# A change to a kernel

A Trainium2 kernel in raw Bass. Each change is traced through the code before it is run; then its result is given, and at the end why.

## The inputs

The reference program's inputs, by name, type and shape:

~~~text
x: float32 [16, 64, 128]
ctx_2048: float32 [16, 64, 256]
mask_BxS2_ik0: int32 [16, 64]
L0_attn_WQ_w: float32 [128, 128]
L0_attn_WQ_b: float32 [128]
L0_attn_WK_w: float32 [128, 128]
L0_attn_WK_b: float32 [128]
L0_attn_WV_w: float32 [128, 128]
L0_attn_WV_b: float32 [128]
L0_attn_Wo_w: float32 [128, 128]
L0_attn_Wo_b: float32 [128]
L0_xattn_w_qkv: float32 [384, 128]
L0_xattn_w_proj: float32 [128, 128]
L0_xattn_b_proj: float32 [128]
L0_ffn_moe_router: float32 [128, 8]
L0_ffn_moe_w13: float32 [8, 128, 512]
L0_ffn_moe_w2: float32 [8, 256, 128]
L1_attn_in_proj_w: float32 [512, 128]
L1_attn_conv_w: float32 [256, 1, 4]
L1_attn_conv_b: float32 [256]
L1_attn_x_proj_w: float32 [96, 256]
L1_attn_dt_head_w: float32 [256, 64]
L1_attn_dt_head_b: float32 [256]
L1_attn_out_proj_w: float32 [128, 256]
L1_attn_D: float32 [256]
L1_xattn_b: float32 [1]
L1_ffn_ln1_w: float32 [128]
L1_ffn_ln1_b: float32 [128]
L1_ffn_w_qkv: float32 [128, 384]
L1_ffn_w_proj: float32 [128, 128]
L1_ffn_ln2_w: float32 [128]
L1_ffn_ln2_b: float32 [128]
L1_ffn_gate_w: float32 [128, 8]
L1_ffn_gate_b: float32 [8]
L1_ffn_w1: float32 [8, 128, 512]
L1_ffn_w2: float32 [8, 512, 128]
~~~

## The kernel

This version passes the check below. Parts that the changes do not touch are left out, as marked.

~~~python
from contextlib import ExitStack
import concourse.bass as bass
from concourse import mybir
ALU = mybir.AluOpType
ACT = mybir.ActivationFunctionType
AX = mybir.AxisListType
F32 = mybir.dt.float32
BF16 = mybir.dt.bfloat16
I32 = mybir.dt.int32
P = 128
EPS = 1e-5
NEG = -1e30
STREAMS = (0, 1)
DVE_STEPS = 134
LAYER_NORMS = 8
CTX_LOADS = 7 * 16
CONST_COLS = {"ident": 128, "causal": 64, "cos": 4, "sin": 4, "nsin": 4, "mask8": 8, "mask4": 4,
              "rank": 8, "select": 32, "ones": 128}
CONST_AT = {}
_at = 0
for _name, _n in CONST_COLS.items():
    CONST_AT[_name] = _at
    _at += _n
N_CONST = _at
PER_TILE = {
    "xT_psum": 7, "xT_ready": 7,
    "qkv_psum": 3, "rope_done": 1, "qkT_psum": 1, "qT_ready": 3, "kmask_ready": 3, "v_ready": 3,
    "ctxT_psum": 1, "ctxT_ready": 1, "ctx_used": 1, "ctx_values_ready": 1, "ctx_prepared": 1,
    "scores_psum": 5, "scores_shifted": 5, "probs_ready": 5, "probsT_psum": 5, "probsT_ready": 5,
    "heads_psum": 4, "heads_ready": 4, "headsT_psum": 3, "headsT_ready": 3, "projected": 3,
    "residual_biased": 3,
    "variance_ready": 8, "rstd_ready": 8, "normed": 8,
    "router_psum": 2, "top_diff": 1, "top_exp": 1, "logits_read": 2,
    "up_psum": 16, "act_ready": 16, "hidden_ready": 8, "down_psum": 16, "expert_added": 16,
    "in_psum": 1, "xpad_ready": 1, "conv_done": 1, "conv_silu": 1, "xdbl_psum": 1, "dt_low_ready": 1,
    "k_squared": 1, "dt_psum": 1, "tanh_ready": 1, "ksum_psum": 1, "kq_ready": 1, "kq_mid": 1, "kq_mid_copied": 1, "kq_split": 1,
    "kq_bc_psum": 4, "kq_bc_ready": 4, "xgain_ready": 1, "drive_ready": 2,
    "decay_raw": 2, "decay_ready": 2, "state_used": 2, "y_summed": 2, "y_ready": 1, "ssm_projected": 1,
}
ONCE = ["x_loaded0", "x_loaded1", "ctx_loaded0", "ctx_loaded1", "out_stored", "result_free", "weights_loaded", "expert_loaded", "late_loaded", "wT_psum", "wT_copied", "prepared_act", "prepared_dve",
        "prepared_pool", "dve_step", "cleared"]
def post_norm_decoder(nc, a, consts, out):
    B, S, D = a["x"].shape
    PAIRS = B * S // P // 2
    E = 8
    NH = 16
    DSTATE, DTR, DIN = 16, 64, 256
    with ExitStack() as ctx:
        def sb(name, shape, dt=F32):
            return ctx.enter_context(nc.sbuf_tensor(name, shape, dt))
        def two(name, shape, dt=F32):
            return [sb(f"{name}{s}", shape, dt) for s in STREAMS]
        sem = {n: ctx.enter_context(nc.semaphore(n)) for n in [*PER_TILE, *ONCE]}
        wide = [ctx.enter_context(nc.psum_tensor(f"wide{s}", [P, 2, 512], F32)) for s in STREAMS]
        misc = [ctx.enter_context(nc.psum_tensor(f"misc{s}", [P, 2, 512], F32)) for s in STREAMS]
# ... lines 56 to 74 left out
        b_v = sb("b_v", [P, P])
        b_o = sb("b_o", [P, 2, P])
        ln_w = sb("ln_w", [P, 2, P])
        ln_b = sb("ln_b", [P, 2, P])
        gate_b = sb("gate_b", [P, E])
        mask_b = sb("mask_b", [P, 1])
        conv_w = sb("conv_w", [P, 2, 4])
        conv_b = sb("conv_b", [P, 2])
        dt_b = sb("dt_b", [P, 2])
        dt_bh = sb("dt_bh", [P, 2])
        skip_d = sb("skip_d", [P, 2])
        minus_half = sb("minus_half", [P, 1])
        X = two("X", [P, LAYER_NORMS + 1, P])
        XT = two("XT", [P, P])
        QK = two("QK", [P, 2 * P])
        QT = two("QT", [P, P])
        KC = two("KC", [P, 4, P])
        CTX = two("CTX", [P, 2 * P])
        CTXT = two("CTXT", [P, P])
        CV = two("CV", [P, 2, P])
# ... lines 95 to 97 left out
        PADI = two("PADI", [P, 64], I32)
        PAD = two("PAD", [P, 64])
        MX = two("MX", [P, NH])
        RC = two("RC", [P, NH])
        OH = two("OH", [P, P])
        OT = two("OT", [P, P])
        XB = two("XB", [P, P])
        R = two("R", [P, P])
        ST = two("ST", [P, 6])
        MV = two("MV", [P, 2])
        VE = two("VE", [P, 1])
        RS = two("RS", [P, 1])
        LG = two("LG", [P, 8, E])
        SM = two("SM", [P, 12])
        G = two("G", [P, E])
        XP = two("XP", [P, 2, 2, 67])
        XC = two("XC", [P, 2, P])
        XS = two("XS", [P, 2, P])
        ZS = two("ZS", [P, 2, P])
        DTL = two("DTL", [DTR, P])
        KKS = two("KKS", [32, P])
        RES = two("RES", [32, P])
        KQ = two("KQ", [32, P])
        KMID = two("KMID", [32, P], BF16)
        SPL = two("SPL", [96, P], BF16)
        TG = XC
        U = two("U", [P, 2, P])
        XU = two("XU", [P, 2, P])
        Y = two("Y", [P, 2, P])
        KB = two("KB", [P, DSTATE, P])
        KKB = two("KKB", [P, DSTATE, P])
        QB = two("QB", [P, DSTATE, P])
        DEC = two("DEC", [P, 2 * DSTATE, 64])
        DRV = two("DRV", [P, DSTATE, P])
        def part(buffers, first, last):
            return [t[:, first:last, :].rearrange("p a b -> p (a b)") for t in buffers]
        PR = part(KKB, 0, 8)
        PT = [t[:, 8:16, :] for t in KKB]
        KM = [t[:, 0:8, :] for t in DRV]
        KX = [t.rearrange("p (h b a k) -> p h b a k", h=8, b=2, a=2) for t in part(QB, 0, 16)]
        HT = [t.rearrange("p (e c t) -> p e c t", e=2, c=4) for t in part(KB, 0, 8)]
        ACTV = [t.rearrange("p (e f) -> p e f", e=2) for t in part(KB, 8, 12)]
        RA = part(KB, 12, 14)
        RB = part(KB, 14, 16)
        raw = [t[:, j, :] for t in (KB[0], KB[1]) for j in range(16)]
        def const(name, parts=P):
            return cst[0:parts, CONST_AT[name]:CONST_AT[name] + CONST_COLS[name]]
        ident = const("ident")
# ... lines 146 to 148 left out
        def value(pair):
            def at(name, k, s):
                n = PER_TILE[name]
                return pair * (2 * n) + (2 * k + s + 1)
            return at
        def wait_apart(engine, *waits):
            waits = [(sem[name], engine.to_reg(value)) for name, value in waits]
            engine.wait_ge(sem["prepared_dve"], 1)
            for semaphore, value in waits:
                engine.wait_ge(semaphore, value)
# ... lines 159 to 164 left out
        def _(sp):
            early_count = []
            def early(dst, src, slow=False):
                early_count.append(dst)
                sp.dma_start(dst, src, allow_slow_non_contiguous=slow).then_inc(sem["weights_loaded"], 16)
            def columns(name):
                return a[name].rearrange("(c p) -> p c", p=P)
            def load_tiles(pair):
                for s in STREAMS:
                    n = pair * 2 + s
                    sp.dma_start(X[s][:, 0, :], x_tiles[n]).then_inc(sem[f"x_loaded{s}"], 16)
                    sp.dma_start(CTX[s][:, :], ctx_tiles[n]).then_inc(sem[f"ctx_loaded{s}"], 16)
                    for b in range(2):
                        for half in range(2):
                            sp.dma_start(CV[s][half * 64:half * 64 + 64, b, :],
                                         ctx_rows[n * 2 + b][:, P:2 * P]).then_inc(sem[f"ctx_loaded{s}"], 16)
                        sp.dma_start(PADI[s][b * 64:b * 64 + 64, :],
                                     a["mask_BxS2_ik0"][n * 2 + b].partition_broadcast(64)
                                     ).then_inc(sem[f"ctx_loaded{s}"], 16)
# ... lines 184 to 221 left out
            def store_tiles(pair):
                at = value(pair)
                for s in STREAMS:
                    sp.wait_ge(sem["normed"], at("normed", 7, s))
                    sp.dma_start(out_tiles[pair * 2 + s], X[s][:, LAYER_NORMS, :]).then_inc(sem["out_stored"], 16)
            with sp.Fori(0, PAIRS - 1) as pair:
                at = value(pair)
                sp.wait_ge(sem["normed"], at("normed", 0, 1))
                sp.wait_ge(sem["ctx_used"], at("ctx_used", 0, 1))
                sp.wait_ge(sem["ctx_values_ready"], at("ctx_values_ready", 0, 1))
# ... lines 232 to 238 left out
        def _(pool):
            nc.gpsimd.memset(minus_half[:, :], -0.5).then_inc(sem["prepared_pool"], 1)
            pool.wait_ge(sem["prepared_pool"], 1)
            pool.wait_ge(sem["weights_loaded"], N_EARLY * 16)
            pool.wait_ge(sem["prepared_dve"], 1)
            with pool.Fori(0, PAIRS) as pair:
                at = value(pair)
                def rstd(n):
                    for s in STREAMS:
                        pool.wait_ge(sem["variance_ready"], at("variance_ready", n, s))
                        nc.gpsimd.tensor_tensor(RS[s][:, :], VE[s][:, :], minus_half[:, :], ALU.pow
                                                ).then_inc(sem["rstd_ready"], 1)
                for s in STREAMS:
                    pool.wait_ge(sem[f"x_loaded{s}"], (pair + 1) * 16)
                    nc.gpsimd.tensor_tensor(XB[s][:, :], X[s][:, 0, :], b_o[:, 0, :], ALU.add
                                            ).then_inc(sem["residual_biased"], 1)
                for s in STREAMS:
                    pool.wait_ge(sem[f"ctx_loaded{s}"], (pair + 1) * CTX_LOADS)
                    pool.wait_ge(sem["ctxT_ready"], at("ctxT_ready", 0, s))
                    keys = CTXT[s][:, :].rearrange("p (b k) -> p b k", b=2).unsqueeze(1)
                    nc.gpsimd.tensor_tensor(KX[s][:, :, :, 0, :], keys.broadcast_to([P, 8, 2, 64]),
# ... lines 260 to 266 left out
                for s in STREAMS:
                    wait_apart(pool, ("ctx_used", at("ctx_used", 0, s)))
                    nc.gpsimd.tensor_scalar(PAD[s][:, :], PAD[s][:, :], mask_b[:, 0:1], None, ALU.add
                                            ).then_inc(sem["ctx_prepared"], 1)
                rstd(0)
                for s in STREAMS:
                    pool.wait_ge(sem["normed"], at("normed", 0, s))
                    nc.gpsimd.tensor_tensor(XB[s][:, :], X[s][:, 1, :], b_o[:, 1, :], ALU.add
                                            ).then_inc(sem["residual_biased"], 1)
                rstd(1)
                rstd(2)
                for c in range(2):
                    for s in STREAMS:
                        if c == 0:
                            pool.wait_ge(sem["kq_bc_ready"], at("kq_bc_ready", 3, s))
                            pool.wait_ge(sem["xgain_ready"], at("xgain_ready", 0, s))
                        else:
                            pool.wait_ge(sem["y_summed"], at("y_summed", 0, s))
                        nc.gpsimd.tensor_tensor(DRV[s][:, :, :], KB[s][:, :, :],
                                                XU[s][:, c, :].unsqueeze(1).broadcast_to([P, DSTATE, P]),
                                                ALU.mult).then_inc(sem["drive_ready"], 1)
                for n in range(3, 7):
                    rstd(n)
                for s in STREAMS:
                    pool.wait_ge(sem["normed"], at("normed", 6, s))
                    nc.gpsimd.tensor_tensor(XB[s][:, :], R[s][:, :], X[s][:, 5, :], ALU.add
                                            ).then_inc(sem["residual_biased"], 1)
                rstd(7)
        @block.scalar
        def _(act):
            act.wait_ge(sem["weights_loaded"], N_EARLY * 16)
            nc.scalar.copy(ident_b[:, :], ident)
            nc.scalar.copy(causal_b[:, :], const("causal"))
            nc.scalar.mul(dt_bh[:, :], dt_b[:, :], 0.5)
            nc.scalar.copy(select_b[:, :], const("select", 96)).then_inc(sem["prepared_act"], 1)
            with act.Fori(0, PAIRS) as pair:
                at = value(pair)
                def x_transposed(i):
                    for s in STREAMS:
                        act.wait_ge(sem["xT_psum"], at("xT_psum", i, s))
                        nc.scalar.copy(XT[s][:, :], misc[s][:, 0, 0:P]).then_inc(sem["xT_ready"], 1)
                def softmax(k, n, scale):
                    for s in STREAMS:
                        act.wait_ge(sem["scores_shifted"], at("scores_shifted", k, s))
                        nc.scalar.activation(PR[s][:, 0:n], PR[s][:, 0:n], ACT.Exp, scale=scale
                                             ).then_inc(sem["probs_ready"], 1)
                    for s in STREAMS:
                        act.wait_ge(sem["probsT_psum"], at("probsT_psum", k, s))
                        nc.scalar.copy(PT[s][:, 0:n // P, :].rearrange("p a b -> p (a b)"),
                                       wide[s][:, :, :].rearrange("p a b -> p (a b)")[:, 0:n]
                                       ).then_inc(sem["probsT_ready"], 1)
                def heads_transposed(i):
                    for s in STREAMS:
                        act.wait_ge(sem["headsT_psum"], at("headsT_psum", i, s))
                        nc.scalar.copy(OT[s][:, :], misc[s][:, 0, 0:P]).then_inc(sem["headsT_ready"], 1)
                act.wait_ge(sem["prepared_dve"], 1)
                for s in STREAMS:
                    act.wait_ge(sem[f"ctx_loaded{s}"], (pair + 1) * CTX_LOADS)
                    act.wait_ge(sem["ctxT_psum"], at("ctxT_psum", 0, s))
                    nc.scalar.copy(CTXT[s][:, :], misc[s][:, 0, 0:P]).then_inc(sem["ctxT_ready"], 1)
                    for half in range(2):
                        rows = slice(half * 64, half * 64 + 64)
# ... lines 329 to 333 left out
                for s in STREAMS:
                    act.wait_ge(sem["qkT_psum"], at("qkT_psum", 0, s))
                    nc.scalar.copy(QT[s][:, :], misc[s][:, 0, 0:P]).then_inc(sem["qT_ready"], 1)
                softmax(0, 1024, 8 ** -0.5)
                heads_transposed(0)
                x_transposed(1)
                for s in STREAMS:
                    act.wait_ge(sem["qkv_psum"], at("qkv_psum", 1, s))
                    nc.scalar.copy(QT[s][:, :], misc[s][:, 1, 0:P]).then_inc(sem["qT_ready"], 1)
                    nc.scalar.copy(V2[s][64:P, :, :, 0:8],
                                   misc[s][64:P, 1, 256:512].rearrange("p (b h d) -> p b h d", b=2, d=8)
# ... lines 345 to 349 left out
                for s in STREAMS:
                    act.wait_ge(sem["top_diff"], at("top_diff", 0, s))
                    nc.scalar.activation(SM[s][:, 5:6], SM[s][:, 4:5], ACT.Exp).then_inc(sem["top_exp"], 1)
                for e in range(E):
                    for s in STREAMS:
                        act.wait_ge(sem["up_psum"], at("up_psum", e, s))
                        nc.scalar.activation(ACTV[s][:, e % 2, :], wide[s][:, e % 2, 0:256], ACT.Silu
                                             ).then_inc(sem["act_ready"], 1)
                x_transposed(3)
                for s in STREAMS:
                    act.wait_ge(sem["in_psum"], at("in_psum", 0, s))
                    nc.scalar.copy(XP[s][:, :, :, 3:67].rearrange("p c b t -> p (c b) t"),
                                   misc[s][:, 1, 0:256].rearrange("p (c t) -> p c t", t=64)
# ... lines 363 to 365 left out
                for s in STREAMS:
                    act.wait_ge(sem["conv_done"], at("conv_done", 0, s))
                    nc.scalar.activation(XS[s][:, :, :], XC[s][:, :, :], ACT.Silu).then_inc(sem["conv_silu"], 1)
                for s in STREAMS:
                    act.wait_ge(sem["xdbl_psum"], at("xdbl_psum", 0, s))
                    nc.scalar.copy(DTL[s][:, :], misc[s][0:DTR, 0, 128:256]).then_inc(sem["dt_low_ready"], 1)
                    nc.scalar.copy(KQ[s][:, :], misc[s][0:32, 0, 256:384]).then_inc(sem["kq_ready"], 1)
                    nc.scalar.activation(KKS[s][:, :], misc[s][0:32, 0, 256:384], ACT.Square
                                         ).then_inc(sem["k_squared"], 1)
                for s in STREAMS:
                    act.wait_ge(sem["kq_mid"], at("kq_mid", 0, s))
                    nc.scalar.copy(SPL[s][32:64, :], KMID[s][:, :]).then_inc(sem["kq_mid_copied"], 1)
                for s in STREAMS:
                    act.wait_ge(sem["dt_psum"], at("dt_psum", 0, s))
                    for c in range(2):
                        last = nc.scalar.activation(TG[s][:, c, :], misc[s][:, 1, c * P:c * P + P], ACT.Tanh,
                                                    bias=dt_bh[:, c:c + 1], scale=0.5)
                    last.then_inc(sem["tanh_ready"], 1)
                for g in range(4):
                    for s in STREAMS:
                        act.wait_ge(sem["kq_bc_psum"], at("kq_bc_psum", g, s))
                        flat = lambda t: t[s][:, 4 * g:4 * g + 4, :].rearrange("p n t -> p (n t)")
                        nc.scalar.copy(flat(KB), wide[s][:, 0, :])
                        nc.scalar.activation(flat(KKB), wide[s][:, 0, :], ACT.Square)
                        nc.scalar.copy(flat(QB), wide[s][:, 1, :]).then_inc(sem["kq_bc_ready"], 1)
                for c in range(2):
                    for s in STREAMS:
                        act.wait_ge(sem["decay_raw"], at("decay_raw", c, s))
                        nc.scalar.activation(DEC[s][:, :, 1:64], DEC[s][:, :, 1:64], ACT.Identity,
                                             bias=one_col, scale=-1.0).then_inc(sem["decay_ready"], 1)
                x_transposed(4)
                softmax(3, 512, 0.25)
                x_transposed(5)
                for s in STREAMS:
                    act.wait_ge(sem["qkv_psum"], at("qkv_psum", 2, s))
                    nc.scalar.copy(QT[s][:, :], misc[s][:, 1, 0:P]).then_inc(sem["qT_ready"], 1)
                    for half in range(2):
                        rows = slice(half * 64, half * 64 + 64)
# ... lines 404 to 410 left out
                for e in range(E):
                    for s in STREAMS:
                        act.wait_ge(sem["up_psum"], at("up_psum", E + e, s))
                        nc.scalar.activation(HT[s][:, e % 2, :, :].rearrange("p c t -> p (c t)"), wide[s][:, e % 2, :],
                                             ACT.Gelu_apprx_tanh).then_inc(sem["act_ready"], 1)
        @block.vector
        def _(dve):
# ... lines 418 to 428 left out
            dve.wait_ge(sem["weights_loaded"], N_EARLY * 16)
            nc.vector.tensor_scalar(mask_b[:, :], mask_b[:, :], 4.0, None, ALU.mult).then_inc(sem["prepared_dve"], 1)
            targets = [(wqkvoT, 0, 4, P, P), (wx, 0, 4, P, P), (win, 0, 4, P, P)]
            for g, (dst, _, n, _, _) in enumerate(targets):
# ... lines 433 to 440 left out
            with dve.Fori(0, PAIRS) as pair:
# ... lines 442 to 444 left out
                def step(instruction, s):
                    instruction.then_inc(sem["dve_step"], 1)
                    count[0] += 1
                    last[s] = count[0]
                def previous(s):
                    dve.wait_ge(sem["dve_step"], pair * DVE_STEPS + last[s])
                def norm(n, source, affine=None, experts=None):
                    for s in STREAMS:
                        if experts is None:
                            previous(s)
                        else:
                            dve.wait_ge(sem["expert_added"], at("expert_added", experts, s))
                        step(nc.vector.bn_stats(ST[s][:, :], source(s)), s)
                    for s in STREAMS:
                        wait_apart(dve, ("dve_step", pair * DVE_STEPS + last[s]))
                        step(nc.vector.bn_aggr(MV[s][:, :], ST[s][:, :]), s)
                    for s in STREAMS:
# ... lines 462 to 464 left out
                    for s in STREAMS:
# ... lines 466 to 468 left out
                        if affine is None:
                            i.then_inc(sem["normed"], 1)
                        else:
                            step(i, s)
                    if affine is not None:
# ... lines 474 to 477 left out
                        for s in STREAMS:
                            previous(s)
                            nc.vector.tensor_tensor(X[s][:, n + 1, :], X[s][:, n + 1, :], ln_b[:, affine, :],
                                                    ALU.add).then_inc(sem["normed"], 1)
                def shift(k, heads, keys):
                    n = heads * keys // 2
                    for s in STREAMS:
                        dve.wait_ge(sem["scores_psum"], at("scores_psum", k, s))
                        sc = wide[s][:, :, 0:n].rearrange("p a (h k) -> p a h k", k=keys)
                        step(nc.vector.tensor_reduce(MX[s][:, 0:heads].rearrange("p (a h) -> p a h", a=2), sc,
                                                     AX.X, ALU.max), s)
                    for s in STREAMS:
                        previous(s)
                        for half in range(2):
                            h = heads // 2
                            i = nc.vector.tensor_tensor(
                                PR[s][:, half * n:half * n + n].rearrange("p (h k) -> p h k", k=keys),
                                wide[s][:, half, 0:n].rearrange("p (h k) -> p h k", k=keys),
                                MX[s][:, half * h:half * h + h].unsqueeze(2).broadcast_to([P, h, keys]), ALU.subtract)
                        i.then_inc(sem["scores_shifted"], 1)
                def heads_normed(i, heads, width):
                    for s in STREAMS:
                        dve.wait_ge(sem["heads_psum"], at("heads_psum", i, s))
                        o = misc[s][:, 1, 0:heads * (width + 1)].rearrange("p (h d) -> p h d", d=width + 1)
                        step(nc.vector.reciprocal(RC[s][:, 0:heads].unsqueeze(2), o[:, :, width:width + 1]), s)
                    for s in STREAMS:
                        previous(s)
                        o = misc[s][:, 1, 0:heads * (width + 1)].rearrange("p (h d) -> p h d", d=width + 1)
                        nc.vector.tensor_tensor(OH[s][:, :].rearrange("p (h d) -> p h d", d=width), o[:, :, 0:width],
                                                RC[s][:, 0:heads].unsqueeze(2).broadcast_to([P, heads, width]),
                                                ALU.mult).then_inc(sem["heads_ready"], 1)
                def mask_keys(i, source):
                    for s in STREAMS:
                        kt, ready, k = source
                        dve.wait_ge(sem[ready], at(ready, k, s))
                        nc.vector.tensor_tensor(KM[s], kt(s).unsqueeze(1).broadcast_to([P, 8, P]),
                                                mask8.broadcast_to([P, 8, P]), ALU.mult
                                                ).then_inc(sem["kmask_ready"], 1)
# ... lines 516 to 526 left out
                for s in STREAMS:
                    previous(s)
                    nc.vector.tensor_tensor(QK[s][:, :], RA[s][:, :], RB[s][:, :], ALU.add).then_inc(sem["rope_done"], 1)
                for s in STREAMS:
                    for half in range(2):
# ... lines 532 to 603 left out
                for s in STREAMS:
                    previous(s)
                    step(nc.vector.scalar_tensor_tensor(out=G[s][:, :], in0=LG[s][:, 5, :], scalar=SM[s][:, 8:9],
                                                        in1=LG[s][:, 6, :], op0=ALU.mult, op1=ALU.add), s)
                def add_expert(k, e, before=None):
                    for s in STREAMS:
                        dve.wait_ge(sem["down_psum"], at("down_psum", k, s))
                        if e == 0:
                            previous(s)
                        else:
                            dve.wait_ge(sem["expert_added"], at("expert_added", k - 1, s))
                        nc.vector.scalar_tensor_tensor(
                            out=R[s][:, :], in0=misc[s][:, e % 2, 256:384], scalar=G[s][:, e:e + 1],
                            in1=(before(s) if before else R[s][:, :]), op0=ALU.mult, op1=ALU.add
                        ).then_inc(sem["expert_added"], 1)
                def gated(e):
                    for s in STREAMS:
                        dve.wait_ge(sem["act_ready"], at("act_ready", e, s))
                        nc.vector.tensor_tensor(HT[s][:, e % 2, 0:2, :].rearrange("p c t -> p (c t)"),
                                                ACTV[s][:, e % 2, :], wide[s][:, e % 2, 256:512], ALU.mult
                                                ).then_inc(sem["hidden_ready"], 1)
# ... lines 625 to 641 left out
                            xc = XC[s][:, c, :].rearrange("p (b t) -> p b t", b=2)
                            i = nc.vector.scalar_tensor_tensor(out=xc, in0=XP[s][:, c, :, j:j + 64],
                                                               scalar=conv_w[:, c, j:j + 1], in1=xc,
                                                               op0=ALU.mult, op1=ALU.add)
                        if j < 3:
                            step(i, s)
                        else:
                            i.then_inc(sem["conv_done"], 1)
                for s in STREAMS:
                    dve.wait_ge(sem["kq_ready"], at("kq_ready", 0, s))
                    step(nc.vector.tensor_copy(SPL[s][0:32, :], KQ[s][:, :]), s)
                for s in STREAMS:
                    previous(s)
                    step(nc.vector.tensor_tensor(RES[s][:, :], KQ[s][:, :], SPL[s][0:32, :],
                                                 ALU.subtract), s)
                for s in STREAMS:
                    previous(s)
                    nc.vector.tensor_copy(KMID[s][:, :], RES[s][:, :]).then_inc(sem["kq_mid"], 1)
                for s in STREAMS:
                    dve.wait_ge(sem["kq_mid"], at("kq_mid", 0, s))
                    nc.vector.tensor_tensor(SPL[s][64:96, :], RES[s][:, :], KMID[s][:, :], ALU.subtract
                                            ).then_inc(sem["kq_split"], 1)
                both = lambda t: t.unsqueeze(1).broadcast_to([P, 2, P])
                for s in STREAMS:
                    dve.wait_ge(sem["tanh_ready"], at("tanh_ready", 0, s))
                    dve.wait_ge(sem["ksum_psum"], at("ksum_psum", 0, s))
                    step(nc.vector.tensor_scalar(TG[s][:, :, :], TG[s][:, :, :], 0.5, 0.5, ALU.mult, ALU.add), s)
                for s in STREAMS:
                    previous(s)
                    step(nc.vector.tensor_tensor(XU[s][:, :, :], TG[s][:, :, :], both(misc[s][:, 0, 384:512]),
                                                 ALU.mult), s)
                for s in STREAMS:
                    previous(s)
                    step(nc.vector.tensor_scalar(XU[s][:, :, :], XU[s][:, :, :], 1.0, None, ALU.add), s)
                for s in STREAMS:
                    previous(s)
                    step(nc.vector.reciprocal(XU[s][:, :, :], XU[s][:, :, :]), s)
                for s in STREAMS:
                    previous(s)
                    step(nc.vector.tensor_tensor(U[s][:, :, :], TG[s][:, :, :], XU[s][:, :, :], ALU.mult), s)
                for s in STREAMS:
                    previous(s)
                    nc.vector.tensor_tensor(XU[s][:, :, :], XS[s][:, :, :], U[s][:, :, :], ALU.mult
                                            ).then_inc(sem["xgain_ready"], 1)
                for c in range(2):
                    for s in STREAMS:
                        if c == 0:
                            dve.wait_ge(sem["kq_bc_ready"], at("kq_bc_ready", 3, s))
                        rows = lambda t: t.rearrange("p n (b t) -> p n b t", b=2)[:, :, :, 1:64]
                        nc.vector.tensor_tensor(
                            DEC[s][:, :, :].rearrange("p (n b) t -> p n b t", b=2)[:, :, :, 1:64], rows(KKB[s][:, :, :]),
                            rows(U[s][:, c:c + 1, :]).broadcast_to([P, DSTATE, 2, 63]), ALU.mult).then_inc(sem["decay_raw"], 1)
                    for s in STREAMS:
                        dve.wait_ge(sem["decay_ready"], at("decay_ready", c, s))
                        dve.wait_ge(sem["drive_ready"], at("drive_ready", c, s))
                        drv = DRV[s][:, :, :].rearrange("p n t -> p (n t)")
                        step(nc.vector.tensor_tensor_scan(drv, DEC[s][:, :, :].rearrange("p n t -> p (n t)"), drv, 0.0,
                                                          ALU.mult, ALU.add), s)
                    for s in STREAMS:
                        previous(s)
                        nc.vector.tensor_tensor(DRV[s][:, :, :], DRV[s][:, :, :], QB[s][:, :, :], ALU.mult
                                                ).then_inc(sem["state_used"], 1)
                    for s in STREAMS:
                        dve.wait_ge(sem["state_used"], at("state_used", c, s))
                        nc.vector.tensor_reduce(Y[s][:, c, :], DRV[s][:, :, :].rearrange("p n t -> p t n"), AX.X,
                                                ALU.add).then_inc(sem["y_summed"], 1)
                for c in range(2):
                    for s in STREAMS:
                        dve.wait_ge(sem["y_summed"], at("y_summed", 1, s))
                        step(nc.vector.scalar_tensor_tensor(out=Y[s][:, c, :], in0=XS[s][:, c, :],
                                                            scalar=skip_d[:, c:c + 1], in1=Y[s][:, c, :],
                                                            op0=ALU.mult, op1=ALU.add), s)
                for s in STREAMS:
                    previous(s)
                    nc.vector.tensor_tensor(Y[s][:, :, :], Y[s][:, :, :], ZS[s][:, :, :], ALU.mult
                                            ).then_inc(sem["y_ready"], 1)
                for s in STREAMS:
                    dve.wait_ge(sem["ssm_projected"], at("ssm_projected", 0, s))
                    step(nc.vector.tensor_tensor(R[s][:, :], misc[s][:, 0, 0:P], X[s][:, 3, :], ALU.add), s)
                norm(3, lambda s: R[s][:, :])
                shift(3, 8, 64)
# ... lines 723 to 726 left out
                norm(4, lambda s: R[s][:, :])
                dve.wait_ge(sem["normed"], at("normed", 4, 1))
                norm(5, lambda s: X[s][:, 5, :], affine=0)
                mask_keys(2, (lambda s: misc[s][:, 0, P:2 * P], "qkv_psum", 2))
# ... lines 731 to 748 left out
        def _(pe):
# ... lines 750 to 764 left out
            with pe.Fori(0, PAIRS) as pair:
                at = value(pair)
                def mm(out_, lhsT, rhs, start=True, stop=True):
                    return nc.tensor.matmul(out_, lhsT, rhs, start=start, stop=stop, skip_group_check=True)
                def transpose_x(i, n):
                    for s in STREAMS:
                        if n:
                            pe.wait_ge(sem["normed"], at("normed", n - 1, s))
                        nc.tensor.transpose(misc[s][:, 0, 0:P], X[s][:, n, :], ident).then_inc(sem["xT_psum"], 1)
                def values_twice(s, w):
                    for b in range(2):
                        for half in range(2):
                            i = mm(misc[s][half * 64:half * 64 + 64, 1, 256 + b * P:256 + b * P + P],
                                   XT[s][:, b * 64:b * 64 + 64], w)
                    return i
                def scores(s, k, queries, keys, n, opened=False):
                    for b in range(2):
                        for c in range(2):
                            i = mm(wide[s][b * 64:b * 64 + 64, c, 0:n], queries[c * 64:c * 64 + 64, b * 64:b * 64 + 64],
                                   keys(c, b), start=not opened)
                    i.then_inc(sem["scores_psum"], 1)
                def transpose_probs(k, blocks):
                    for s in STREAMS:
                        pe.wait_ge(sem["probs_ready"], at("probs_ready", k, s))
                        flat = wide[s][:, :, :].rearrange("p a b -> p (a b)")
                        for j in range(blocks):
                            i = nc.tensor.transpose(flat[:, j * P:j * P + P], PR[s][:, j * P:j * P + P], ident)
                        i.then_inc(sem["probsT_psum"], 1)
                def attend(k, blocks, width, values):
                    for s in STREAMS:
                        pe.wait_ge(sem["probsT_ready"], at("probsT_ready", k, s))
                        for j in range(blocks):
                            for b in range(2):
                                h, v = values(s, j, b)
                                n = v.shape[1] * (width + 1)
                                i = mm(misc[s][b * 64:b * 64 + 64, 1, h * (width + 1):h * (width + 1) + n],
                                       PT[s][:, j, b * 64:b * 64 + 64], v.rearrange("p h d -> p (h d)"))
                        if k != 1:
                            i.then_inc(sem["heads_psum"], 1)
                def project(i, k, w):
                    for s in STREAMS:
                        pe.wait_ge(sem["heads_ready"], at("heads_ready", k, s))
                        nc.tensor.transpose(misc[s][:, 0, 0:P], OH[s][:, :], ident).then_inc(sem["headsT_psum"], 1)
                    for s in STREAMS:
                        pe.wait_ge(sem["headsT_ready"], at("headsT_ready", i, s))
                        mm(misc[s][:, 0, P:2 * P], OT[s][:, :], w).then_inc(sem["projected"], 1)
# ... lines 811 to 857 left out
                def experts(k0, up_w, down_w, chunks, hidden):
                    def up(e):
                        for s in STREAMS:
                            for c in range(4):
                                i = mm(wide[s][:, e % 2, c * P:c * P + P], up_w[:, e, c * P:c * P + P], XT[s][:, :])
                            i.then_inc(sem["up_psum"], 1)
                    def down(e):
                        for s in STREAMS:
                            pe.wait_ge(sem[hidden], at(hidden, (k0 if hidden == "act_ready" else 0) + e, s))
                            if e >= 2:
                                pe.wait_ge(sem["expert_added"], at("expert_added", k0 + e - 2, s))
                            for c in range(chunks):
                                i = mm(misc[s][:, e % 2, 256:384], HT[s][:, e % 2, c, :], down_w[:, e, c, :],
                                       start=(c == 0), stop=(c == chunks - 1))
                            i.then_inc(sem["down_psum"], 1)
                    return up, down
                transpose_x(2, 2)
                for s in STREAMS:
                    pe.wait_ge(sem["xT_ready"], at("xT_ready", 2, s))
                    mm(misc[s][:, 1, 0:E], XT[s][:, :], router[:, :]).then_inc(sem["router_psum"], 1)
                pe.wait_ge(sem["expert_loaded"], 16 * 2 * E)
                up, down = experts(0, w13, w2, 2, "hidden_ready")
# ... lines 880 to 898 left out
                for s in STREAMS:
                    pe.wait_ge(sem["dt_low_ready"], at("dt_low_ready", 0, s))
                    for c in range(2):
                        i = mm(misc[s][:, 1, c * P:c * P + P], wdt[:, c, :], DTL[s][:, :])
                    i.then_inc(sem["dt_psum"], 1)
                    pe.wait_ge(sem["k_squared"], at("k_squared", 0, s))
                    mm(misc[s][:, 0, 384:512], const("ones", DSTATE), KKS[s][0:DSTATE, :]).then_inc(sem["ksum_psum"], 1)
                pe.wait_ge(sem["kq_mid_copied"], at("kq_mid_copied", 0, 1))
                pe.wait_ge(sem["kq_split"], at("kq_split", 0, 1))
                for g in range(4):
                    for s in STREAMS:
                        if g:
                            pe.wait_ge(sem["kq_bc_ready"], at("kq_bc_ready", g - 1, s))
                        for kq in range(2):
                            for j in range(4):
                                n = 16 * kq + 4 * g + j
                                i = mm(wide[s][:, kq, j * P:j * P + P], select_b[:, n:n + 1].broadcast_to([96, P]), SPL[s][:, :])
                        i.then_inc(sem["kq_bc_psum"], 1)
                for s in STREAMS:
                    pe.wait_ge(sem["y_ready"], at("y_ready", 0, s))
                    for c in range(2):
                        i = mm(misc[s][:, 0, 0:P], Y[s][:, c, :], wout[:, c, :], start=(c == 0), stop=(c == 1))
                    i.then_inc(sem["ssm_projected"], 1)
                transpose_x(4, 4)
                for s in STREAMS:
                    for c in range(2):
                        mm(wide[s][:, c, 0:256], ident, PAD[s][:, :].unsqueeze(1).broadcast_to([P, 4, 64]), stop=False)
                    wait_apart(pe, ("xT_ready", at("xT_ready", 4, s)))
# ... lines 927 to 944 left out
                for s in STREAMS:
                    pe.wait_ge(sem["xT_ready"], at("xT_ready", 6, s))
                    mm(misc[s][:, 1, 0:E], XT[s][:, :], gate_w[:, :]).then_inc(sem["router_psum"], 1)
                pe.wait_ge(sem["logits_read"], at("logits_read", 1, 1))
                pe.wait_ge(sem["late_loaded"], 16 * 2 * E)
                up, down = experts(E, w1, w2b, 4, "act_ready")
                up(0)
                for e in range(1, E):
                    up(e)
                    down(e - 1)
                down(E - 1)
                pe.wait_ge(sem["normed"], at("normed", 7, 1))
N_EARLY = 30
_INS = ["x", "ctx_2048", "mask_BxS2_ik0", "L0_attn_WQ_w", "L0_attn_WQ_b", "L0_attn_WK_w", "L0_attn_WK_b",
        "L0_attn_WV_w", "L0_attn_WV_b", "L0_attn_Wo_w", "L0_attn_Wo_b", "L0_xattn_w_qkv", "L0_xattn_w_proj",
        "L0_xattn_b_proj", "L0_ffn_moe_router", "L0_ffn_moe_w13", "L0_ffn_moe_w2", "L1_attn_in_proj_w",
        "L1_attn_conv_w", "L1_attn_conv_b", "L1_attn_x_proj_w", "L1_attn_dt_head_w", "L1_attn_dt_head_b",
        "L1_attn_out_proj_w", "L1_attn_D", "L1_xattn_b", "L1_ffn_ln1_w", "L1_ffn_ln1_b", "L1_ffn_w_qkv",
        "L1_ffn_w_proj", "L1_ffn_ln2_w", "L1_ffn_ln2_b", "L1_ffn_gate_w", "L1_ffn_gate_b", "L1_ffn_w1", "L1_ffn_w2"]
def constants(np):
    p = np.arange(P)
    c = np.zeros((P, N_CONST), np.float32)
    def put(name, v):
        c[:, CONST_AT[name]:CONST_AT[name] + CONST_COLS[name]] = v
# ... lines 969 to 977 left out
    put("rank", np.tile(8.0 - np.arange(8), (P, 1)))
# ... lines 979 to 981 left out
def kernel(**inputs):
# ... lines 983 to 988 left out
    for name in _INS:
        v = _np.ascontiguousarray(inputs[name])
        arrays[f"in_{name}_dram"] = v
        args[name] = nc.dram_tensor(f"in_{name}_dram", v.shape, _mybir.dt.from_np(v.dtype), kind="ExternalInput").ap()
    arrays["consts_dram"] = constants(_np)
    consts = nc.dram_tensor("consts_dram", (P, N_CONST), _mybir.dt.float32, kind="ExternalInput").ap()
    out = nc.dram_tensor("out_0_dram", (16, 64, 128), _mybir.dt.float32, kind="ExternalOutput").ap()
# ... lines 996 to 999 left out
~~~

## The check

Each version is built for the chip and then run in the instruction-level simulator with its race detector on. The run must end, and the outputs must be finite and agree with the reference within bounds. A version can fail by a data race, a semaphore race, a deadlock, NaN or inf, wrong values, a read of memory that it has not written, or a refusal by the build. The simulator fills memory that was never written with NaN and refuses most reads of bytes that still belong to an earlier tile.

## Change 1, to the kernel above

~~~diff
--- before.py
+++ after.py
@@ -9,9 +9,10 @@
 I32 = mybir.dt.int32
 P = 128
 EPS = 1e-5
+DT_FLOOR = -80.0
 NEG = -1e30
 STREAMS = (0, 1)
-DVE_STEPS = 134
+DVE_STEPS = 126
 LAYER_NORMS = 8
 CTX_LOADS = 7 * 16
 CONST_COLS = {"ident": 128, "causal": 64, "cos": 4, "sin": 4, "nsin": 4, "mask8": 8, "mask4": 4,
@@ -33,9 +34,9 @@
     "router_psum": 2, "top_diff": 1, "top_exp": 1, "logits_read": 2,
     "up_psum": 16, "act_ready": 16, "hidden_ready": 8, "down_psum": 16, "expert_added": 16,
     "in_psum": 1, "xpad_ready": 1, "conv_done": 1, "conv_silu": 1, "xdbl_psum": 1, "dt_low_ready": 1,
-    "k_squared": 1, "dt_psum": 1, "tanh_ready": 1, "ksum_psum": 1, "kq_ready": 1, "kq_mid": 1, "kq_mid_copied": 1, "kq_split": 1,
-    "kq_bc_psum": 4, "kq_bc_ready": 4, "xgain_ready": 1, "drive_ready": 2,
-    "decay_raw": 2, "decay_ready": 2, "state_used": 2, "y_summed": 2, "y_ready": 1, "ssm_projected": 1,
+    "k_squared": 1, "dt_psum": 1, "dt_floored": 1, "dt_exp_ready": 1, "ksum_psum": 1, "kq_ready": 1, "kq_mid": 1, "kq_mid_copied": 1, "kq_split": 1,
+    "kq_bc_psum": 4, "kq_bc_ready": 4, "q_bc_ready": 4, "xgain_ready": 1, "drive_ready": 2,
+    "decay_raw": 2, "decay_ready": 2, "state_used": 2, "y_psum": 2, "y_ready": 1, "ssm_projected": 1,
 }
 ONCE = ["x_loaded0", "x_loaded1", "ctx_loaded0", "ctx_loaded1", "out_stored", "result_free", "weights_loaded", "expert_loaded", "late_loaded", "wT_psum", "wT_copied", "prepared_act", "prepared_dve",
         "prepared_pool", "dve_step", "cleared"]
@@ -81,7 +82,6 @@
         conv_w = sb("conv_w", [P, 2, 4])
         conv_b = sb("conv_b", [P, 2])
         dt_b = sb("dt_b", [P, 2])
-        dt_bh = sb("dt_bh", [P, 2])
         skip_d = sb("skip_d", [P, 2])
         minus_half = sb("minus_half", [P, 1])
         X = two("X", [P, LAYER_NORMS + 1, P])
@@ -281,7 +281,7 @@
                             pool.wait_ge(sem["kq_bc_ready"], at("kq_bc_ready", 3, s))
                             pool.wait_ge(sem["xgain_ready"], at("xgain_ready", 0, s))
                         else:
-                            pool.wait_ge(sem["y_summed"], at("y_summed", 0, s))
+                            pool.wait_ge(sem["y_psum"], at("y_psum", 0, s))
                         nc.gpsimd.tensor_tensor(DRV[s][:, :, :], KB[s][:, :, :],
                                                 XU[s][:, c, :].unsqueeze(1).broadcast_to([P, DSTATE, P]),
                                                 ALU.mult).then_inc(sem["drive_ready"], 1)
@@ -297,7 +297,6 @@
             act.wait_ge(sem["weights_loaded"], N_EARLY * 16)
             nc.scalar.copy(ident_b[:, :], ident)
             nc.scalar.copy(causal_b[:, :], const("causal"))
-            nc.scalar.mul(dt_bh[:, :], dt_b[:, :], 0.5)
             nc.scalar.copy(select_b[:, :], const("select", 96)).then_inc(sem["prepared_act"], 1)
             with act.Fori(0, PAIRS) as pair:
                 at = value(pair)
@@ -376,18 +375,15 @@
                     act.wait_ge(sem["kq_mid"], at("kq_mid", 0, s))
                     nc.scalar.copy(SPL[s][32:64, :], KMID[s][:, :]).then_inc(sem["kq_mid_copied"], 1)
                 for s in STREAMS:
-                    act.wait_ge(sem["dt_psum"], at("dt_psum", 0, s))
-                    for c in range(2):
-                        last = nc.scalar.activation(TG[s][:, c, :], misc[s][:, 1, c * P:c * P + P], ACT.Tanh,
-                                                    bias=dt_bh[:, c:c + 1], scale=0.5)
-                    last.then_inc(sem["tanh_ready"], 1)
+                    act.wait_ge(sem["dt_floored"], at("dt_floored", 0, s))
+                    nc.scalar.activation(TG[s][:, :, :], TG[s][:, :, :], ACT.Exp, scale=-1.0
+                                         ).then_inc(sem["dt_exp_ready"], 1)
                 for g in range(4):
                     for s in STREAMS:
                         act.wait_ge(sem["kq_bc_psum"], at("kq_bc_psum", g, s))
                         flat = lambda t: t[s][:, 4 * g:4 * g + 4, :].rearrange("p n t -> p (n t)")
                         nc.scalar.copy(flat(KB), wide[s][:, 0, :])
-                        nc.scalar.activation(flat(KKB), wide[s][:, 0, :], ACT.Square)
-                        nc.scalar.copy(flat(QB), wide[s][:, 1, :]).then_inc(sem["kq_bc_ready"], 1)
+                        nc.scalar.activation(flat(KKB), wide[s][:, 0, :], ACT.Square).then_inc(sem["kq_bc_ready"], 1)
                 for c in range(2):
                     for s in STREAMS:
                         act.wait_ge(sem["decay_raw"], at("decay_raw", c, s))
@@ -486,7 +482,6 @@
                         sc = wide[s][:, :, 0:n].rearrange("p a (h k) -> p a h k", k=keys)
                         step(nc.vector.tensor_reduce(MX[s][:, 0:heads].rearrange("p (a h) -> p a h", a=2), sc,
                                                      AX.X, ALU.max), s)
-                    for s in STREAMS:
                         previous(s)
                         for half in range(2):
                             h = heads // 2
@@ -648,6 +643,12 @@
                         else:
                             i.then_inc(sem["conv_done"], 1)
                 for s in STREAMS:
+                    dve.wait_ge(sem["dt_psum"], at("dt_psum", 0, s))
+                    for c in range(2):
+                        i = nc.vector.tensor_scalar(TG[s][:, c, :], misc[s][:, 1, c * P:c * P + P], dt_b[:, c:c + 1],
+                                                    DT_FLOOR, ALU.add, ALU.max)
+                    i.then_inc(sem["dt_floored"], 1)
+                for s in STREAMS:
                     dve.wait_ge(sem["kq_ready"], at("kq_ready", 0, s))
                     step(nc.vector.tensor_copy(SPL[s][0:32, :], KQ[s][:, :]), s)
                 for s in STREAMS:
@@ -661,24 +662,20 @@
                     dve.wait_ge(sem["kq_mid"], at("kq_mid", 0, s))
                     nc.vector.tensor_tensor(SPL[s][64:96, :], RES[s][:, :], KMID[s][:, :], ALU.subtract
                                             ).then_inc(sem["kq_split"], 1)
-                both = lambda t: t.unsqueeze(1).broadcast_to([P, 2, P])
-                for s in STREAMS:
-                    dve.wait_ge(sem["tanh_ready"], at("tanh_ready", 0, s))
+                for g in range(4):
+                    for s in STREAMS:
+                        dve.wait_ge(sem["kq_bc_psum"], at("kq_bc_psum", g, s))
+                        nc.vector.tensor_copy(QB[s][:, 4 * g:4 * g + 4, :].rearrange("p n t -> p (n t)"),
+                                              wide[s][:, 1, :]).then_inc(sem["q_bc_ready"], 1)
+                for s in STREAMS:
+                    dve.wait_ge(sem["dt_exp_ready"], at("dt_exp_ready", 0, s))
                     dve.wait_ge(sem["ksum_psum"], at("ksum_psum", 0, s))
-                    step(nc.vector.tensor_scalar(TG[s][:, :, :], TG[s][:, :, :], 0.5, 0.5, ALU.mult, ALU.add), s)
+                    step(nc.vector.scalar_tensor_tensor(
+                        out=U[s][:, :, :], in0=TG[s][:, :, :], scalar=1.0,
+                        in1=misc[s][:, 0, 384:512].unsqueeze(1).broadcast_to([P, 2, P]), op0=ALU.add, op1=ALU.add), s)
                 for s in STREAMS:
                     previous(s)
-                    step(nc.vector.tensor_tensor(XU[s][:, :, :], TG[s][:, :, :], both(misc[s][:, 0, 384:512]),
-                                                 ALU.mult), s)
-                for s in STREAMS:
-                    previous(s)
-                    step(nc.vector.tensor_scalar(XU[s][:, :, :], XU[s][:, :, :], 1.0, None, ALU.add), s)
-                for s in STREAMS:
-                    previous(s)
-                    step(nc.vector.reciprocal(XU[s][:, :, :], XU[s][:, :, :]), s)
-                for s in STREAMS:
-                    previous(s)
-                    step(nc.vector.tensor_tensor(U[s][:, :, :], TG[s][:, :, :], XU[s][:, :, :], ALU.mult), s)
+                    step(nc.vector.reciprocal(U[s][:, :, :], U[s][:, :, :]), s)
                 for s in STREAMS:
                     previous(s)
                     nc.vector.tensor_tensor(XU[s][:, :, :], XS[s][:, :, :], U[s][:, :, :], ALU.mult
@@ -701,16 +698,13 @@
                         previous(s)
                         nc.vector.tensor_tensor(DRV[s][:, :, :], DRV[s][:, :, :], QB[s][:, :, :], ALU.mult
                                                 ).then_inc(sem["state_used"], 1)
-                    for s in STREAMS:
-                        dve.wait_ge(sem["state_used"], at("state_used", c, s))
-                        nc.vector.tensor_reduce(Y[s][:, c, :], DRV[s][:, :, :].rearrange("p n t -> p t n"), AX.X,
-                                                ALU.add).then_inc(sem["y_summed"], 1)
-                for c in range(2):
-                    for s in STREAMS:
-                        dve.wait_ge(sem["y_summed"], at("y_summed", 1, s))
-                        step(nc.vector.scalar_tensor_tensor(out=Y[s][:, c, :], in0=XS[s][:, c, :],
-                                                            scalar=skip_d[:, c:c + 1], in1=Y[s][:, c, :],
-                                                            op0=ALU.mult, op1=ALU.add), s)
+                for s in STREAMS:
+                    dve.wait_ge(sem["y_psum"], at("y_psum", 1, s))
+                    for c in range(2):
+                        i = nc.vector.scalar_tensor_tensor(out=Y[s][:, c, :], in0=XS[s][:, c, :],
+                                                           scalar=skip_d[:, c:c + 1], in1=misc[s][:, 1, c * P:c * P + P],
+                                                           op0=ALU.mult, op1=ALU.add)
+                    step(i, s)
                 for s in STREAMS:
                     previous(s)
                     nc.vector.tensor_tensor(Y[s][:, :, :], Y[s][:, :, :], ZS[s][:, :, :], ALU.mult
@@ -909,11 +903,19 @@
                     for s in STREAMS:
                         if g:
                             pe.wait_ge(sem["kq_bc_ready"], at("kq_bc_ready", g - 1, s))
+                            pe.wait_ge(sem["q_bc_ready"], at("q_bc_ready", g - 1, s))
                         for kq in range(2):
                             for j in range(4):
                                 n = 16 * kq + 4 * g + j
                                 i = mm(wide[s][:, kq, j * P:j * P + P], select_b[:, n:n + 1].broadcast_to([96, P]), SPL[s][:, :])
                         i.then_inc(sem["kq_bc_psum"], 1)
+                for c in range(2):
+                    for s in STREAMS:
+                        pe.wait_ge(sem["state_used"], at("state_used", c, s))
+                        for n in range(DSTATE):
+                            i = mm(misc[s][:, 1, c * P:c * P + P], ident, DRV[s][:, n, :], start=(n == 0),
+                                   stop=(n == DSTATE - 1))
+                        i.then_inc(sem["y_psum"], 1)
                 for s in STREAMS:
                     pe.wait_ge(sem["y_ready"], at("y_ready", 0, s))
                     for c in range(2):
@@ -953,7 +955,7 @@
                     up(e)
                     down(e - 1)
                 down(E - 1)
-                pe.wait_ge(sem["normed"], at("normed", 7, 1))
+                pe.wait_ge(sem["expert_added"], at("expert_added", 2 * E - 1, 1))
 N_EARLY = 30
 _INS = ["x", "ctx_2048", "mask_BxS2_ik0", "L0_attn_WQ_w", "L0_attn_WQ_b", "L0_attn_WK_w", "L0_attn_WK_b",
         "L0_attn_WV_w", "L0_attn_WV_b", "L0_attn_Wo_w", "L0_attn_Wo_b", "L0_xattn_w_qkv", "L0_xattn_w_proj",
~~~

### Trace

1. The diff, hunk by hunk.
   - `DT_FLOOR` is added and `DVE_STEPS` goes from 134 to 126.
   - `PER_TILE` drops `tanh_ready` and `y_summed`. It gains `dt_floored`, `dt_exp_ready`, `q_bc_ready` (4) and `y_psum` (2).
   - `dt_bh` and the `nc.scalar.mul` that filled it are removed.
   - Pool's c=1 drive waits on `y_psum` at index 0.
   - ACT's Tanh from `misc` bank 1 becomes an in-place Exp on `TG`. The ACT copy into `QB` is removed, and `kq_bc_ready` sits on Square.
   - `shift` merges its two stream loops.
   - DVE gains the floor from `misc[s]` bank 1 into `TG`, the copies of `wide[s]` bank 1 into `QB`, and a new `U` chain. It loses the y reduction and reads y from `misc[s]` bank 1.
   - PE gains a `q_bc_ready` wait and 16-matmul sums into `misc[s]` bank 1. Its last wait becomes `expert_added`.

2. Step count. Removed: five gain steps of two streams (10) and the skip with four (4), 14 in all. Added: two gain steps of two streams (4) and the skip with one per stream (2), 6 in all. 134 - 14 + 6 = 126, equal to the constant. The merged `shift` still makes one step per stream. Pair 1 therefore starts at 126 exactly.

3. Semaphores. The printed lists hold 60 + 16 = 76 names before and 78 after, under the 256 the Trainium skill gives per core. The code that increments `cleared` is left out and is not guessed at.

4. The floor: `tensor_scalar(TG[s][:, c, :], misc[s][:, 1, ...], dt_b[:, c:c + 1], DT_FLOOR, ALU.add, ALU.max)`. It has one PSUM input, an SBUF output, a [P,1] fp32 scalar and an immediate. `dt_b` is loaded under `weights_loaded`, which DVE waits for before its loop. `TG = XC`: can ACT's Silu still be reading `XC`? `dt_psum` follows `dt_low_ready`, incremented by ACT after the Silu of both streams in program order, and ScalarE's queue is strict FIFO. The Silu reads have ended. Both c writes precede the single increment, in a strict FIFO queue.

5. Does the new wait on `dt_psum`, ahead of the kq split, close a cycle? PE's dt matmul for a stream needs `dt_low_ready`, and `ksum` needs `k_squared`. ACT issues `dt_low_ready`, `kq_ready` and `k_squared` for both streams before its first `kq_mid` wait. So DVE gets `dt_psum` 1 and 2 in pair 0, then `kq_ready`, then gives `kq_mid`. ACT copies `SPL`, then waits `dt_floored`, which DVE gave earlier. No cycle. PE's concurrent `ksum` writes bank 0 while DVE reads bank 1.

6. The gain's value. Before, with g = 0.5·tanh(z/2) + 0.5, U = g / (1 + g·k). Now TG = exp(-max(z, -80)) and U = 1 / (TG + 1 + k). Since 1/g = 1 + exp(-z), these are equal. At z = -80, exp(80) is about 5.5e34, finite in fp32, and its reciprocal 1.8e-35 is a normal number. At large z, Exp goes to 0 and U to 1/(1 + k). The ones matmul over `KKS` makes k a sum of squares, so the denominator is at least 1. `U` is written by `scalar_tensor_tensor` with one PSUM input, after `dt_exp_ready` and `ksum_psum`, then `previous(s)` precedes the reciprocal and again the `XU` product. `XS` is complete, since `dt_exp_ready` comes later than its Silu on ACT.

7. The `QB` copies. For g=0, PE writes both banks of `wide[s]` and increments `kq_bc_psum` to 1 (s=0) and 2 (s=1). ACT reads bank 0 and DVE bank 1, so there is no shared bank. For g=1, PE waits `kq_bc_ready` and `q_bc_ready` at 1 and 2 before rewriting; for g=2 at 3 and 4; for g=3 at 5 and 6. What protects the last reads, g=3 of `q_bc_ready` (7 and 8), which PE never waits for directly? The next printed `wide` write is the PAD matmul after `transpose_x(4, 4)`, which waits `normed` of norm 3, later on DVE than the copies. The y sums also wait `state_used`. That closes the reuse.

8. `KX` is `QB`. Could DVE overwrite keys that PE still reads? The copy waits `kq_bc_psum`, issued on PE after the earlier matmuls, which the Trainium skill says complete in program order. Pool's key writes precede those matmuls. Then is `DRV * QB` on the same engine a bare read-after-write? Between them stand steps of the `U` chain and the scan. `previous(s)` waits for the scan's increment, issued after all eight copies on a strict FIFO engine. Ordered.

9. `kq_bc_ready` on Square. `KB`'s copy precedes Square on ACT, so Pool reading `KB` and DVE reading `KKB` at value 7 or 8 see finished data. `QB` no longer has an ACT producer, and step 8 supplies its order.

10. The y sums. In order (c,s), PE waits `state_used` 1, 2, 3, 4 in pair 0 and increments `y_psum` to 1, 2, 3, 4. Each group is `ident` against `DRV[s][:, n, :]`, start at n=0, stop at n=15, giving sum over n of DRV per partition, as the removed reduction did. The output is 128 fp32 columns within bank 1. Does the c=1 start harm c=0? Start clears written-bits over the whole bank and quadrants but no data. Group c=0 is already closed for that stream, because PE runs (0,0),(0,1),(1,0),(1,1). Its columns keep their sums. The dt data that stood in these columns was read by DVE long before `state_used`.

11. `DRV` reuse. Pool's c=1 write waits `y_psum` 1 or 2, after PE's 16 reads. DVE's scan waits `drive_ready`. DVE's later `KM` writes into `DRV` come after its wait on `y_psum` at 3 or 4. For `DEC`, DVE's c=1 write follows `previous(s)` on both c=0 scans, so removing the `state_used` wait exposes nothing there. Cycle check: DVE c=1 needs Pool c=1, which needs PE c=0, which needs DVE c=0 `state_used`, issued before DVE's c=1 waits. It runs through.

12. The skip. DVE waits `y_psum` at 3 (s=0) and 4 (s=1), so both c groups of the stream are complete. While it reads `misc[0]` bank 1, PE may write `misc[1]`, a different bank. The output projection goes to bank 0 and only after `y_ready`. Both skip writes precede one step, and `previous(s)` gates the product with `ZS`.

13. Merged `shift`: reduce s=0, `previous(0)`, two subtracts, `scores_shifted`, then s=1. The increment order stays s=0, s=1. PE reuses `wide[0]` only after `probs_ready`, which follows `scores_shifted`. The printed `scores` needs nothing from the other stream. Mostly a scheduling change.

14. PE's final wait: `expert_added` at index 15, s=1, is pair·32 + 32, the last increment of the pair. It covers DVE's last reads of `misc` banks 0 and 1 for both streams. What did `normed` 7 cover besides? Norm 7's printed body works on SBUF (`ST`, `MV`, `X`), its call is left out, and PE writes PSUM only. ACT's early next-pair writes released by PE, such as `CTXT` and `XT`, are not norm operands. Pool reaches the next pair only after its own `rstd(7)`. The start of PE's next pair is partly left out. PE's read of the new X tile cannot have leaned on `normed` 7, which says nothing about the next load.

15. Removed names: `tanh_ready`, `y_summed` and `dt_bh` have no remaining use in printed lines. SBUF use falls by `dt_bh`.

16. Weighing. No fault was found. The riskiest new access is PE's read of `DRV` against Pool's c=1 rewrite, closed by `pool.wait_ge(sem["y_psum"], at("y_psum", 0, s))`. Next is PE's early entry to the next pair, closed on the printed side by the full `expert_added` count. The forecast is a pass, with the remaining doubt in the lines left out.

Verdict before the run: it passes the check (chance of passing: 89 in 100).

### Result

The version passed the check.

## Why change 1 passed

A near version produced NaN or inf:

~~~text
NonfiniteError: dt.float32@misc0_set+512:[[1024, 128], [1, 128]]_acted has 1845 nonfinite elements, 11.260986328125%
~~~

From that version to this one (the hunks that bear on the fault; 2 others are left out):

~~~diff
--- before.py
+++ after.py
@@ -10,4 +10,5 @@
 P = 128
 EPS = 1e-5
+DT_FLOOR = -80.0
 NEG = -1e30
 STREAMS = (0, 1)
@@ -34,5 +35,5 @@
     "up_psum": 16, "act_ready": 16, "hidden_ready": 8, "down_psum": 16, "expert_added": 16,
     "in_psum": 1, "xpad_ready": 1, "conv_done": 1, "conv_silu": 1, "xdbl_psum": 1, "dt_low_ready": 1,
-    "k_squared": 1, "dt_psum": 1, "dt_exp_ready": 1, "ksum_psum": 1, "kq_ready": 1, "kq_mid": 1, "kq_mid_copied": 1, "kq_split": 1,
+    "k_squared": 1, "dt_psum": 1, "dt_floored": 1, "dt_exp_ready": 1, "ksum_psum": 1, "kq_ready": 1, "kq_mid": 1, "kq_mid_copied": 1, "kq_split": 1,
     "kq_bc_psum": 4, "kq_bc_ready": 4, "q_bc_ready": 4, "xgain_ready": 1, "drive_ready": 2,
     "decay_raw": 2, "decay_ready": 2, "state_used": 2, "y_psum": 2, "y_ready": 1, "ssm_projected": 1,
@@ -377,9 +376,7 @@
                     nc.scalar.copy(SPL[s][32:64, :], KMID[s][:, :]).then_inc(sem["kq_mid_copied"], 1)
                 for s in STREAMS:
-                    act.wait_ge(sem["dt_psum"], at("dt_psum", 0, s))
-                    for c in range(2):
-                        last = nc.scalar.activation(TG[s][:, c, :], misc[s][:, 1, c * P:c * P + P], ACT.Exp,
-                                                    bias=minus_dt_b[:, c:c + 1], scale=-1.0)
-                    last.then_inc(sem["dt_exp_ready"], 1)
+                    act.wait_ge(sem["dt_floored"], at("dt_floored", 0, s))
+                    nc.scalar.activation(TG[s][:, :, :], TG[s][:, :, :], ACT.Exp, scale=-1.0
+                                         ).then_inc(sem["dt_exp_ready"], 1)
                 for g in range(4):
                     for s in STREAMS:
@@ -646,4 +643,10 @@
                         else:
                             i.then_inc(sem["conv_done"], 1)
+                for s in STREAMS:
+                    dve.wait_ge(sem["dt_psum"], at("dt_psum", 0, s))
+                    for c in range(2):
+                        i = nc.vector.tensor_scalar(TG[s][:, c, :], misc[s][:, 1, c * P:c * P + P], dt_b[:, c:c + 1],
+                                                    DT_FLOOR, ALU.add, ALU.max)
+                    i.then_inc(sem["dt_floored"], 1)
                 for s in STREAMS:
                     dve.wait_ge(sem["kq_ready"], at("kq_ready", 0, s))
~~~

The likeliest break is the range of the new exponential. The gain moved from `ACT.Tanh`, which is bounded, to `ACT.Exp` with `scale=-1.0`, which grows without bound as the pre-activation z goes negative. fp32 ends near 3.4e38, so Exp overflows once -z exceeds about 88.7; that is arithmetic.

The near version applied Exp straight to `misc[s][:, 1, c * P:c * P + P]` with `bias=minus_dt_b[:, c:c + 1]`. Its message names `misc0_set+512`, a 128 by 128 view whose start is bank 1, c = 0 of stream 0, and the suffix `_acted`, the activated value: 1845 of 16384, which is 11.26 percent. The test data therefore does reach z below the limit, and the checker rejects the infinity on the way, even though a reciprocal could have turned it into 0.

In this version DVE adds `dt_b` and applies `DT_FLOOR, ALU.add, ALU.max` first, and ACT waits `dt_floored`. The largest Exp is exp(80), about 5.5e34, and its reciprocal, about 1.8e-35, is a normal fp32 number. Where z is below -80 the true gain is smaller still, so the floor costs nothing visible.

The new hand-offs hold as well: `y_psum` guards `DRV`, and `q_bc_ready` guards the bank 1 copies of groups 0 to 2; the last group's are covered by the later `normed` wait, as step 7 says.

The trace in hindsight. Step 6 decided it: it carries z = -80 through Exp and the reciprocal. Its "these are equal" is false below the floor: for z < -80 TG is exp(80), not exp(-z); the difference is negligible. Step 16 calls the `DRV` rewrite the "riskiest new access"; the near run shows that the exponential's range was the sharper risk, which step 6 had already closed. The recounts stand: 14 steps removed and 6 added give 126, semaphores go from 76 to 78, and the last wait is pair·32 + 32. Steps 3, 8 and 14 leave unprinted code open (the code behind `cleared`, `KX` use, the norm 7 call and the start of PE's next pair). The pass settles these for the simulator only; the chip was not run.

To carry over. When a bounded activation such as Tanh is replaced by Exp, bound its argument before the instruction, and check the largest value and its reciprocal against fp32 range; a later reciprocal does not excuse an infinity that the checker sees on the way.
